# A change to a kernel

A Trainium2 kernel in raw Bass. Each change is traced through the code before it is run; then its result is given, and at the end why.

## The inputs

The reference program's inputs, by name, type and shape:

~~~text
L0_attn_X: float32 [8, 512, 128]
L0_attn_W_q: float32 [256, 128]
L0_attn_W_k: float32 [256, 128]
L0_attn_W_v: float32 [256, 128]
L0_attn_W_o: float32 [128, 256]
L0_attn_lambda_q1: float32 [16, 8]
L0_attn_lambda_k1: float32 [16, 8]
L0_attn_lambda_q2: float32 [16, 8]
L0_attn_lambda_k2: float32 [16, 8]
L0_attn_rms_scale: float32 [16]
L0_ffn_routing_token: float32 [128]
L0_ffn_gamma_light: float32 [128]
L0_ffn_w1_light: float32 [128, 64]
L0_ffn_b1_light: float32 [64]
L0_ffn_w2_light: float32 [64, 128]
L0_ffn_b2_light: float32 [128]
L0_ffn_gamma_heavy: float32 [128]
L0_ffn_w1_heavy: float32 [128, 512]
L0_ffn_b1_heavy: float32 [512]
L0_ffn_w2_heavy: float32 [512, 128]
L0_ffn_b2_heavy: float32 [128]
~~~

## The kernel

This version passes the check below. Parts that the changes do not touch are left out, as marked.

~~~python
from contextlib import ExitStack
import concourse.bass as bass
from concourse import mybir
F32 = mybir.dt.float32
BF16 = mybir.dt.bfloat16
U32 = mybir.dt.uint32
ALU = mybir.AluOpType
ACT = mybir.ActivationFunctionType
AX = mybir.AxisListType
P = 128
B = 8
N = 512
D = 128
H = 16
DH = 8
QB = N // P
TILES = B * QB
D2 = 2 * DH * H
COMBOS = 2 * H
PAIRS = H // 2
SPLITS = 6
Q_PARTS = (0, 1, 2, 0, 1, 0)
K_PARTS = (0, 0, 0, 1, 1, 2)
KR = SPLITS * DH
KM = KR + 3
HV = 2 * DH + 1
LIGHT = 64
HEAVY = 512
HC = HEAVY // P
TOPK = 128
ITERS = 50
K_ROUTE = 8.0
REBASE = 10
CLIP = 60.0
LN_EPS = 1e-5
NEG = -1.0e30
CUT = -87.3365
SCALE = float(DH) ** -0.5
GROUPS = 5
REBASES = -(-(ITERS - 1) // REBASE)
LAMBDA_INIT = 0.8
LN2 = 0.6931471805599453
LOG_K = 2.0794415416798357
REBASES = -(-(ITERS - 1) // REBASE)
LAMBDA_INIT = 0.8
LN2 = 0.6931471805599453
LOG_K = 2.0794415416798357
REBASES = -(-(ITERS - 1) // REBASE)
LAMBDA_INIT = 0.8
LN2 = 0.6931471805599453
LOG_K = 2.0794415416798357
REBASES = -(-(ITERS - 1) // REBASE)
LAMBDA_INIT = 0.8
LN2 = 0.6931471805599453
LOG_K = 2.0794415416798357
REBASES = -(-(ITERS - 1) // REBASE)
LAMBDA_INIT = 0.8
LN2 = 0.6931471805599453
LOG_K = 2.0794415416798357
REBASES = -(-(ITERS - 1) // REBASE)
LAMBDA_INIT = 0.8
LN2 = 0.6931471805599453
LOG_K = 2.0794415416798357
REBASES = -(-(ITERS - 1) // REBASE)
LAMBDA_INIT = 0.8
LN2 = 0.6931471805599453
LOG_K = 2.0794415416798357
REBASES = -(-(ITERS - 1) // REBASE)
LAMBDA_INIT = 0.8
LN2 = 0.6931471805599453
LOG_K = 2.0794415416798357
LOG_SHIFT = 32
class Chain:
    def __init__(self, engine, done, start=0):
        self.engine, self.done, self.start, self.n = engine, done, start, 0
    def __call__(self, instruction):
        self.n += 1
        instruction.then_inc(self.done, 1)
        self.engine.wait_ge(self.done, self.start + self.n)
class Chain:
    def __init__(self, engine, done, start=0):
        self.engine, self.done, self.start, self.n = engine, done, start, 0
    def __call__(self, instruction):
        self.n += 1
        instruction.then_inc(self.done, 1)
        self.engine.wait_ge(self.done, self.start + self.n)
class Chain:
    def __init__(self, engine, done, start=0):
        self.engine, self.done, self.start, self.n = engine, done, start, 0
    def __call__(self, instruction):
        self.n += 1
        instruction.then_inc(self.done, 1)
        self.engine.wait_ge(self.done, self.start + self.n)
class Chain:
    def __init__(self, engine, done, start=0):
        self.engine, self.done, self.start, self.n = engine, done, start, 0
    def __call__(self, instruction):
        self.n += 1
        instruction.then_inc(self.done, 1)
        self.engine.wait_ge(self.done, self.start + self.n)
class Chain:
    def __init__(self, engine, done, start=0):
        self.engine, self.done, self.start, self.n = engine, done, start, 0
    def __call__(self, instruction):
        self.n += 1
        instruction.then_inc(self.done, 1)
        self.engine.wait_ge(self.done, self.start + self.n)
class Chain:
    def __init__(self, engine, done, start=0):
        self.engine, self.done, self.start, self.n = engine, done, start, 0
    def __call__(self, instruction):
        self.n += 1
        instruction.then_inc(self.done, 1)
        self.engine.wait_ge(self.done, self.start + self.n)
class Chain:
    def __init__(self, engine, done, start=0):
        self.engine, self.done, self.start, self.n = engine, done, start, 0
    def __call__(self, instruction):
        self.n += 1
        instruction.then_inc(self.done, 1)
        self.engine.wait_ge(self.done, self.start + self.n)
class Chain:
    def __init__(self, engine, done, start=0):
        self.engine, self.done, self.start, self.n = engine, done, start, 0
    def __call__(self, instruction):
        self.n += 1
        instruction.then_inc(self.done, 1)
        self.engine.wait_ge(self.done, self.start + self.n)
def program(nc, X, Wq, Wk, Wv, Wo, lq1, lk1, lq2, lk2, rms_scale, route, g_l, w1_l, b1_l, w2_l, b2_l,
            g_h, w1_h, b1_h, w2_h, b2_h, out):
    ctx = ExitStack()
    with ctx:
        ctx.enter_context(nc.allow_non_contiguous_dma("small vectors and rearranged scratch"))
        def sb(name, shape, dt=F32):
            return ctx.enter_context(nc.sbuf_tensor(name, shape, dt))
        def sem(name):
            return ctx.enter_context(nc.semaphore(name))
        q_dram = nc.dram_tensor("q_scratch", (B, COMBOS, KM, N), BF16, kind="Internal").ap()
        k_dram = nc.dram_tensor("k_scratch", (B, COMBOS, KR, N), BF16, kind="Internal").ap()
        v_dram = nc.dram_tensor("v_scratch", (B, P, PAIRS, QB * 2 * HV), F32, kind="Internal").ap()
        u_dram = nc.dram_tensor("u_scratch", (TILES, P), F32, kind="Internal").ap()
        ident = sb("ident", [P, P])
        ident_bf = sb("ident_bf", [P, P], BF16)
        causal_bf = sb("causal_bf", [P, P], BF16)
        eps_col = sb("eps_col", [P, 1])
        shift_col = sb("shift_col", [P, 1])
        w_rows = sb("w_rows", [P, 8, P])
        w_qkv = sb("w_qkv", [P, 6, P])
        w_o = sb("w_o", [P, 2, P])
        o_scale = sb("o_scale", [P, 1])
        lam_in = sb("lam_in", [P, 4, H * DH])
        lam_prod = sb("lam_prod", [P, 2, H * DH])
        lam_sum = sb("lam_sum", [P, 2, H])
        coef = sb("coef", [P, H, 2])
# ... lines 155 to 162 left out
        x = sb("x", [P, TILES, D])
        attn = sb("attn", [P, B, QB, H, 2 * DH])
        st = sb("st", [P, TILES, 6])
        mv = sb("mv", [P, TILES, 2])
        ve = sb("ve", [P, TILES])
        lg = sb("lg", [P, TILES])
        rs = sb("rs", [P, TILES])
        tn = sb("tn", [P, TILES])
        psum = ctx.enter_context(nc.psum_tensor("psum", [P, 8, N], F32))
# ... lines 172 to 182 left out
        def dve_chain(dve):
            return Chain(dve, s_dve, dve_steps[0])
        def newton(dve, link, y, v, t):
            link(nc.vector.tensor_tensor(t, y, y, ALU.mult))
            link(nc.vector.tensor_tensor(t, t, v, ALU.mult))
            link(nc.vector.tensor_scalar(t, t, -0.5, 1.5, ALU.mult, ALU.add))
            link(nc.vector.tensor_tensor(y, y, t, ALU.mult))
        def row_stats(dve, link, src):
            for i in range(TILES):
                ins = nc.vector.bn_stats(st[:, i, :], src(i))
            link(ins)
            for i in range(TILES):
                ins = nc.vector.bn_aggr(mv[:, i, :], st[:, i, :])
            link(ins)
            link(nc.vector.tensor_scalar(ve[:, :], mv[:, :, 1], LN_EPS, None, ALU.add))
        W_DMAS = [0]
        with nc.Block() as block:
            @block.sync
            def _(sp):
                for b in range(B):
                    sp.dma_start(x[:, b * QB:(b + 1) * QB, :],
                                 X[b].rearrange("(t p) d -> p t d", p=P)).then_inc(s_x, 16)
                row = lambda v: v.rearrange("(a n) -> a n", a=1)
                col = lambda v: v.rearrange("(d a) -> d a", a=1)
                loads = [(w_rows[:, 2 * w + t, :], W[t * P:(t + 1) * P, :])
                         for w, W in enumerate((Wq, Wk, Wv)) for t in range(2)]
                loads += [(w_rows[:, 6 + t, :], Wo[:, t * P:(t + 1) * P]) for t in range(2)]
                loads += [(o_scale[r * 2 * DH:(r + 1) * 2 * DH, :], col(rms_scale)) for r in range(P // (2 * DH))]
                loads += [(lam_in[:, i, :], L.rearrange("h d -> (h d)").rearrange("(a n) -> a n", a=1)
                           .to_broadcast([P, H * DH])) for i, L in enumerate((lq1, lq2, lk1, lk2))]
                loads += [(route_row[:, :], row(route).to_broadcast([P, D])),
                          (w1[:, 0:LIGHT], w1_l), (w1[:, LIGHT:], w1_h),
                          (gam[:, 0:1], col(g_l)), (gam[:, 1:2], col(g_h)),
                          (b1c[0:LIGHT, 0:1], col(b1_l)), (b1c[:, 1:], b1_h.rearrange("(c p) -> p c", p=P)),
                          (w2h[:, :, :], w2_h.rearrange("(c p) d -> p c d", p=P)), (w2l[:, :], w2_l),
                          (b2[:, 0, :], row(b2_l).to_broadcast([P, D])),
                          (b2[:, 1, :], row(b2_h).to_broadcast([P, D]))]
                for dst, src in loads:
                    sp.dma_start(dst, src).then_inc(s_w, 16)
                W_DMAS[0] = 16 * len(loads)
            @block.gpsimd
            def _(pool):
                nc.gpsimd.memset(ident[:, :], 0.0).then_inc(s_const, 1)
                nc.gpsimd.memset(ident_bf[:, :], 0.0).then_inc(s_const, 1)
                nc.gpsimd.memset(causal_bf[:, :], 0.0).then_inc(s_const, 1)
                nc.gpsimd.memset(eps_col[:, :], LN_EPS).then_inc(s_const, 1)
                nc.gpsimd.memset(shift_col[:, :], 0.5 * LOG_SHIFT * LN2).then_inc(s_const, 1)
                pool.wait_ge(s_const, 5)
                for tile, op, fill in ((ident, ALU.not_equal, 1.0), (ident_bf, ALU.not_equal, 1.0),
                                       (causal_bf, ALU.is_ge, NEG)):
                    nc.gpsimd.affine_select(out=tile[:, :], in_=tile[:, :], compare_op=op, fill=fill, base=0,
                                            pattern=[[-1, P]], channel_multiplier=1).then_inc(s_const, 1)
            @block.tensor
            def _(pe):
                pe.wait_ge(s_const, 8)
                pe.wait_ge(s_w, W_DMAS[0])
                for i in range(8):
                    ins = nc.tensor.transpose(psum[:, i // 4, (i % 4) * P:(i % 4 + 1) * P], w_rows[:, i, :], ident[:, :])
                ins.then_inc(s_wt, 1)
            @block.vector
            def _(dve):
                link = dve_chain(dve)
                dve.wait_ge(s_w, W_DMAS[0])
                link(nc.vector.tensor_tensor(lam_prod[:, :, :], lam_in[:, 0:2, :], lam_in[:, 2:4, :], ALU.mult))
                nc.vector.tensor_reduce(lam_sum[:, :, :], lam_prod[:, :, :].rearrange("p a (h d) -> p a h d", d=DH),
                                        AX.X, ALU.add).then_inc(s_stat, 1)
                link(nc.vector.tensor_scalar(o_scale[:, :], o_scale[:, :], 1.0 - LAMBDA_INIT, None, ALU.mult))
                nc.vector.tensor_scalar(w1g[:, 0:LIGHT], w1[:, 0:LIGHT], gam[:, 0:1], None, ALU.mult)
                nc.vector.tensor_scalar(w1g[:, LIGHT:], w1[:, LIGHT:], gam[:, 1:2], None, ALU.mult)
                dve.wait_ge(s_wt, 1)
                nc.vector.tensor_copy(w_qkv[:, :, :].rearrange("p a n -> p (a n)"),
                                      psum[:, 0:2, :].rearrange("p a n -> p (a n)")[:, 0:6 * P])
                nc.vector.tensor_scalar(w_o[:, :, :], psum[:, 1, 2 * P:4 * P].rearrange("p (a n) -> p a n", a=2),
                                        o_scale[:, 0:1], None, ALU.mult)
                dve.wait_ge(s_x, 16 * B)
                row_stats(dve, link, lambda i: x[:, i, :])
                nc.vector.memset(coef[:, :, 0], 1.0).then_inc(s_stat, 1)
                dve.wait_ge(s_exp0, 2)
                newton(dve, link, rs[:, :], ve[:, :], tn[:, :])
                link(nc.vector.tensor_tensor(coef[:, :, 1], lam_sum[:, 1, :], lam_sum[:, 0, :], ALU.subtract))
                link(nc.vector.tensor_scalar(coef[:, :, 1], coef[:, :, 1], -LAMBDA_INIT, None, ALU.add))
                dve_steps[0] += link.n
            @block.scalar
            def _(act):
                act.wait_ge(s_stat, 1)
                nc.scalar.activation(lam_sum[:, :, :], lam_sum[:, :, :], ACT.Exp).then_inc(s_exp0, 1)
                act.wait_ge(s_stat, 2)
                nc.scalar.activation(lg[:, :], ve[:, :], ACT.Ln).then_inc(s_log, 1)
                act.wait_ge(s_log, 1)
                nc.scalar.activation(rs[:, :], lg[:, :], ACT.Exp, scale=-0.5).then_inc(s_exp0, 1)
        s_xn = sem("s_xn")
        s_xt = sem("s_xt")
        s_xtc = sem("s_xtc")
        s_proj = sem("s_proj")
        s_hi = sem("s_hi")
        s_res = sem("s_res")
        s_mid = sem("s_mid")
        s_res2 = sem("s_res2")
        s_low = sem("s_low")
        s_vp = sem("s_vp")
        s_v = sem("s_v")
        s_ones = sem("s_ones")
        s_zrow = sem("s_zrow")
        s_zout = sem("s_zout")
        s_qk_out = sem("s_qk_out")
        s_v_out = sem("s_v_out")
        QK_OUT = 2 * SPLITS * 2 * 16
        with ExitStack() as local:
            def tmp(name, shape, dt=F32):
                return local.enter_context(nc.sbuf_tensor(name, shape, dt))
            xn = tmp("xn", [P, 2, QB, D])
            xn_t = tmp("xn_t", [P, 2, N])
            parts = tmp("parts", [P, 4, 3, N], BF16)
            res = tmp("res", [P, 4, N])
            v_out = tmp("v_out", [P, PAIRS, QB, 2, HV])
            zrow = tmp("zrow", [COMBOS, (KM - KR) * N], BF16)
            block = local.enter_context(nc.Block())
            @block.gpsimd
            def _(pool):
                nc.gpsimd.memset(v_out[:, :, :, :, :], 1.0).then_inc(s_ones, 1)
                nc.gpsimd.memset(zrow[:, :], 0.0).then_inc(s_zrow, 1)
                with pool.Fori(0, B) as b:
                    for i in range(4):
                        pool.wait_ge(s_res, 4 * b + i + 1)
                        pool.sem_inc(s_pool_go, 1)
                        nc.gpsimd.tensor_copy(parts[:, i, 1, :], res[:, i, :]).then_inc(s_mid, 1)
                        pool.wait_ge(s_mid, 4 * b + i + 1)
                        nc.gpsimd.tensor_tensor(parts[:, i, 2, :], res[:, i, :], parts[:, i, 1, :],
                                                ALU.subtract).then_inc(s_low, 1)
            @block.vector
            def _(dve):
                with dve.Fori(0, B) as b:
                    for t in range(QB):
                        i = b * QB + t
                        nc.vector.tensor_scalar(xn[:, 0, t, :], x[:, i, :], mv[:, i, 0:1], rs[:, bass.ds(i, 1)],
                                                ALU.subtract, ALU.mult).then_inc(s_xn, 1)
                    for i in range(4):
                        dve.wait_ge(s_hi, 4 * b + i + 1)
                        nc.vector.tensor_tensor(res[:, i, :], psum[:, 1 + i, :], parts[:, i, 0, :],
                                                ALU.subtract).then_inc(s_res, 1)
                    for t in range(QB):
                        if t == 0:
                            dve.wait_ge(s_ones, 1)
                        dve.wait_ge(s_vp, QB * b + (t | 1) + 1)
                        nc.vector.tensor_copy(
                            v_out[:, :, t, :, 0:2 * DH],
                            psum[:, 5 + t // 2, (t % 2) * D2:(t % 2 + 1) * D2]
                            .rearrange("p (a h d) -> p a h d", a=PAIRS, h=2)).then_inc(s_v, 1)
                    dve.wait_ge(s_qk_out, QK_OUT * (b + 1))
                    dve.wait_ge(s_v_out, 16 * (b + 1))
            @block.tensor
            def _(pe):
                with pe.Fori(0, B) as b:
                    pe.wait_ge(s_xn, QB * (b + 1))
                    for t in range(QB):
                        ins = nc.tensor.transpose(psum[:, 0, t * P:(t + 1) * P], xn[:, 0, t, :], ident[:, :])
                    ins.then_inc(s_xt, 1)
                    pe.wait_ge(s_xtc, b + 1)
                    for i in range(4):
                        nc.tensor.matmul(psum[:, 1 + i, :], w_qkv[:, i, :], xn_t[:, 0, :],
                                         start=True, stop=True).then_inc(s_proj, 1)
                    for t in range(QB):
                        nc.tensor.matmul(psum[:, 5 + t // 2, (t % 2) * D2:(t % 2 + 1) * D2],
                                         xn_t[:, 0, t * P:(t + 1) * P],
                                         w_qkv[:, 4:6, :].rearrange("p a n -> p (a n)"),
                                         start=True, stop=True).then_inc(s_vp, 1)
                    pe.wait_ge(s_res, 4 * (b + 1))
                    pe.wait_ge(s_v, QB * (b + 1))
            @block.scalar
            def _(act):
                with act.Fori(0, B) as b:
                    act.wait_ge(s_xt, b + 1)
                    nc.scalar.copy(xn_t[:, 0, :], psum[:, 0, :]).then_inc(s_xtc, 1)
                    for i in range(4):
                        act.wait_ge(s_proj, 4 * b + i + 1)
                        nc.scalar.copy(parts[:, i, 0, :], psum[:, 1 + i, :]).then_inc(s_hi, 1)
                    act.wait_ge(s_qk_out, QK_OUT * (b + 1))
            @block.sync
            def _(sp):
                sp.wait_ge(s_zrow, 1)
                for b in range(B):
                    sp.dma_start(q_dram[b, :, KR:KM, :], zrow[:, :].rearrange("c (r n) -> c r n", n=N))\
                      .then_inc(s_zout, 16)
                with sp.Fori(0, B) as b:
                    sp.wait_ge(s_low, 4 * (b + 1))
                    for which, dram, order in ((0, q_dram, Q_PARTS), (1, k_dram, K_PARTS)):
                        for j, part in enumerate(order):
                            for t in range(2):
                                sp.dma_start(dram[b, t * H:(t + 1) * H, j * DH:(j + 1) * DH, :],
                                             parts[:, 2 * which + t, part, :]).then_inc(s_qk_out, 16)
                    sp.wait_ge(s_v, QB * (b + 1))
                    sp.dma_start(v_dram[b], v_out[:, :, :, :, :].rearrange("p a t h v -> p a (t h v)"))\
                      .then_inc(s_v_out, 16)
                sp.wait_ge(s_qk_out, QK_OUT * B)
                sp.wait_ge(s_v_out, 16 * B)
                sp.wait_ge(s_zout, 16 * B)
        s_load = [sem(f"s_load{p}") for p in range(PAIRS)]
        s_vload = [sem(f"s_vload{p}") for p in range(PAIRS)]
        s_mrow = [sem(f"s_mrow{p}") for p in range(PAIRS)]
        s_kones = sem("s_kones")
        s_score = sem("s_score")
        s_prob = sem("s_prob")
        s_masked = sem("s_masked")
        s_pv = sem("s_pv")
        s_pvc = sem("s_pvc")
        s_ot = sem("s_ot")
        s_oh = sem("s_oh")
        s_rec = sem("s_rec")
        s_recl = sem("s_recl")
        s_o = sem("s_o")
        s_max = sem("s_max")
        s_maxr = sem("s_maxr")
        s_msplit = sem("s_msplit")
        s_mchain = sem("s_mchain")
        s_mt = sem("s_mt")
        s_mtc = sem("s_mtc")
        s_zero = sem("s_zero")
        EXP_BANK, RING, PV_BANK, OT_BANK = (0, 2), (4, 5), 6, 7
        MAX_AHEAD = PAIRS - 2
        ROWS_AHEAD = MAX_AHEAD - 1
        GROUP_CELLS = (
            ((0, 0, 0, 0), (1, 0, 1, 0)),
            ((2, 0, 0, 0), (3, 0, 1, 0)),
            ((0, 1, 0, 0), (0, 3, 0, 384), (1, 1, 1, 0), (1, 3, 1, 384)),
            ((2, 1, 0, 0), (2, 3, 0, 384), (3, 1, 1, 0), (3, 3, 1, 384)),
            ((0, 2, 0, 0), (1, 2, 0, 256), (2, 2, 1, 0), (3, 2, 1, 256)))
        MAX_TILES = tuple((3, (c,)) for c in range(4)) + tuple((2, (c,)) for c in range(4)) \
            + ((1, (0, 1)), (1, (2, 3)), (0, (0, 1, 2, 3)))
        MT = len(MAX_TILES)
        SLOT_TILES = (2, 2, 2, 3, 2)
        def pair_at(b, p, shift):
            row, pair = b + (p + shift) // PAIRS, (p + shift) % PAIRS
            if isinstance(row, int) and not 0 <= row < B:
                return None
            return row, pair, PAIRS * row + pair
        def positive(count):
            return not isinstance(count, int) or count > 0
        with ExitStack() as local:
            def tmp(name, shape, dt=F32):
                return local.enter_context(nc.sbuf_tensor(name, shape, dt))
            q_st = tmp("q_st", [P, 2 * PAIRS, N], BF16)
            k_st = tmp("k_st", [P, COMBOS, N], BF16)
            v_aug = tmp("v_aug", [P, PAIRS, QB * 2 * HV])
            probs = tmp("probs", [P, 2, GROUPS, 2, N])
            nmax = tmp("nmax", [P, 2, QB, 4])
            nres = tmp("nres", [P, 2, QB, 4])
            nparts = tmp("nparts", [P, 2, QB, 4, 3], BF16)
            nrow = tmp("nrow", [12, 2, N], BF16)
            o_t = tmp("o_t", [P, N])
            recip = tmp("recip", [P, QB, 4])
            o_half = tmp("o_half", [P, 2, QB, 4, 2 * DH])
            block = local.enter_context(nc.Block())
            def rows(pair, c):
                return 64 * (c % 2), 2 * pair + c // 2
            def over_rows(engine, body):
                body(0)
                with engine.Fori(1, B - 1) as b:
                    body(b)
                body(B - 1)
            @block.sync
            def _(sp):
                def load(at):
                    b, p, _ = at
                    for half in range(2):
                        src = slice(4 * p + half, 4 * p + half + 3, 2)
                        sp.dma_start(q_st[64 * half:64 * half + KM, 2 * p:2 * p + 2, :],
                                     q_dram[b, src].rearrange("s r n -> r s n")).then_inc(s_load[p], 16)
                        sp.dma_start(k_st[64 * half:64 * half + KR, src, :],
                                     k_dram[b, src].rearrange("s r n -> r s n")).then_inc(s_load[p], 16)
                def load_v(at):
                    b, p, _ = at
                    sp.dma_start(v_aug[:, p, :], v_dram[b, :, p, :]).then_inc(s_vload[p], 16)
                def max_rows(at):
                    _, p, n = at
                    sp.wait_ge(s_mtc, n + 1)
                    for c in range(4):
                        r0, s = rows(p, c)
                        sp.dma_start(q_st[r0 + KR:r0 + KM, s, :], nrow[3 * c:3 * c + 3, p % 2, :])\
                          .then_inc(s_mrow[p], 16)
                def body(b):
                    for p in range(PAIRS):
                        n = PAIRS * b + p
                        at = pair_at(b, p, ROWS_AHEAD)
                        if at:
                            max_rows(at)
                        prev = pair_at(b, p, -1)
                        at = pair_at(b, p, PAIRS - 1)
                        if prev and at:
                            sp.wait_ge(s_pv, prev[2] + 1)
                            load_v(at)
                        at = pair_at(b, p, PAIRS)
                        if at:
                            sp.wait_ge(s_score, GROUPS * (n + 1))
                            load(at)
                sp.wait_ge(s_kones, 4)
                for p in range(PAIRS):
                    load((0, p, p))
                    load_v((0, p, p))
                for p in range(ROWS_AHEAD):
                    max_rows((0, p, p))
                over_rows(sp, body)
            @block.gpsimd
            def _(pool):
                nc.gpsimd.memset(q_st[:, :, :].bitcast(U32), 0).then_inc(s_kones, 1)
                nc.gpsimd.memset(k_st[:, :, :].bitcast(U32), 0).then_inc(s_kones, 1)
                pool.wait_ge(s_kones, 2)
                for half in range(2):
                    nc.gpsimd.memset(k_st[64 * half:64 * half + 64, half::2, :], 1.0).then_inc(s_kones, 1)
                def split_max(at):
                    _, p, n = at
                    pool.wait_ge(s_maxr, MT * (n + 1))
                    if positive(n - 1):
                        pool.wait_ge(s_mt, n - 1)
                    pool.sem_inc(s_pool_go, 1)
                    link = Chain(pool, s_mchain, 4 * n)
                    a, r, o = nmax[:, p % 2], nres[:, p % 2], nparts[:, p % 2]
                    link(nc.gpsimd.tensor_copy(o[:, :, :, 0], a))
                    link(nc.gpsimd.tensor_tensor(r, a, o[:, :, :, 0], ALU.subtract))
                    pool.sem_inc(s_pool_go, 1)
                    link(nc.gpsimd.tensor_copy(o[:, :, :, 1], r))
                    link(nc.gpsimd.tensor_tensor(r, r, o[:, :, :, 1], ALU.subtract))
                    pool.sem_inc(s_pool_go, 1)
                    nc.gpsimd.tensor_copy(o[:, :, :, 2], r).then_inc(s_msplit, 1)
                def mask(n, p, g):
                    pool.wait_ge(s_prob, GROUPS * n + g + 1)
                    cells = probs[:, p % 2, g]
                    if g < 2:
                        views = (cells[:, :, 0:P],)
                    elif g < 4:
                        views = (cells[:, :, 0:P], cells[:, :, 3 * P:4 * P])
                    else:
                        views = (cells.rearrange("p a (k n) -> p (a k) n", n=2 * P)[:, :, 0:P],)
                    pool.sem_inc(s_pool_go, 1)
                    for v in views:
                        ins = nc.gpsimd.affine_select(out=v, in_=v, compare_op=ALU.is_ge, fill=0.0, base=0,
                                                      pattern=[[0, v.shape[1]], [1, P]], channel_multiplier=-1)
                    ins.then_inc(s_masked, 1)
                def join(at):
                    b, p, n = at
                    pool.wait_ge(s_oh, n + 1)
                    oh = o_half[:, p % 2].rearrange("p t (h a) d -> p t h a d", a=2)
                    nc.gpsimd.tensor_tensor(attn[:, b, :, 2 * p:2 * p + 2, :], oh[:, :, :, 0, :], oh[:, :, :, 1, :],
                                            ALU.add).then_inc(s_o, 1)
                def body(b):
                    for p in range(PAIRS):
                        n = PAIRS * b + p
                        for g in range(GROUPS):
                            mask(n, p, g)
                            at = pair_at(b, p, -2)
                            if g == 0 and at:
                                join(at)
                            at = pair_at(b, p, MAX_AHEAD - 1)
                            if g == 1 and at and (at[2] if isinstance(at[2], int) else MAX_AHEAD) >= MAX_AHEAD:
                                split_max(at)
                for n in range(MAX_AHEAD):
                    split_max((0, n, n))
                over_rows(pool, body)
                for shift in (-2, -1):
                    join(pair_at(B, 0, shift) or pair_at(B - 1, 0, PAIRS + shift))
            @block.tensor
            def _(pe):
# ... lines 544 to 572 left out
                def scores(b, p, g):
# ... lines 574 to 583 left out
                    ins.then_inc(s_score, 1)
                def values(at, part):
                    b, p, n = at
                    if part == 0:
# ... lines 588 to 603 left out
                def out_transpose(at):
# ... lines 605 to 608 left out
                    m = n + 1 + ROWS_AHEAD
                    pe.wait_ge(s_mtc, min(m + 1, PAIRS * B) if isinstance(m, int) else m + 1)
                    for t in range(QB):
                        ins = nc.tensor.transpose(psum[:, OT_BANK, t * P:(t + 1) * P], o_t[:, t * P:(t + 1) * P],
                                                  ident[:, :])
                    ins.then_inc(s_ot, 1)
                def body(b):
                    for p in range(PAIRS):
                        prev = pair_at(b, p, -1)
                        ahead = pair_at(b, p, MAX_AHEAD)
                        k = 0
                        for g in range(GROUPS):
                            scores(b, p, g)
                            if prev and g in (1, 2, 3):
                                values(prev, g - 1)
                            for _ in range(SLOT_TILES[g]):
                                if ahead:
                                    max_tile(ahead, k)
                                    k += 1
                            if g == 2 and pair_at(b, p, ROWS_AHEAD):
                                max_transpose(pair_at(b, p, ROWS_AHEAD))
                        if prev:
                            out_transpose(prev)
# ... lines 632 to 643 left out
            def _(act):
                def rows_copy(at):
                    _, p, n = at
                    act.wait_ge(s_mt, n + 1)
                    if positive(n - 1):
                        b = at[0]
                        if p >= 2:
                            act.wait_ge(s_mrow[p - 2], 64 * (b + 1))
                        else:
                            act.wait_ge(s_mrow[PAIRS - 2 + p], 64 * b)
                    nc.scalar.copy(nrow[:, p % 2, :], psum[:, OT_BANK, :].bitcast(BF16)[0:12, 0:N]).then_inc(s_mtc, 1)
                def pv_copy(at):
                    _, p, n = at
                    act.wait_ge(s_pv, n + 1)
                    if positive(n):
                        act.wait_ge(s_ot, n)
                    nc.scalar.copy(o_t[:, :], psum[:, PV_BANK, :]).then_inc(s_pvc, 1)
                def body(b):
                    for p in range(PAIRS):
                        n = PAIRS * b + p
                        for g in range(GROUPS):
                            act.wait_ge(s_score, GROUPS * n + g + 1)
                            if g == 0 and positive(n - 1):
                                act.wait_ge(s_pv, n - 1)
                            base = EXP_BANK[(GROUPS * p + g) % 2]
                            nc.scalar.activation(probs[:, p % 2, g], psum[:, base:base + 2, :], ACT.Exp,
                                                 scale=SCALE).then_inc(s_prob, 1)
                            if g == 2 and pair_at(b, p, ROWS_AHEAD):
                                rows_copy(pair_at(b, p, ROWS_AHEAD))
                            if g == 3 and pair_at(b, p, -1):
                                pv_copy(pair_at(b, p, -1))
                for n in range(ROWS_AHEAD):
                    rows_copy((0, n, n))
                over_rows(act, body)
                pv_copy((B - 1, PAIRS - 1, PAIRS * B - 1))
            @block.vector
            def _(dve):
                def max_tile(at, k):
# ... lines 682 to 688 left out
                    nc.vector.tensor_reduce(nmax[:, p % 2, qb, combos[0]:combos[-1] + 1],
                                            bank[:, 0:len(combos) * w].rearrange("p (a n) -> p a n", n=w),
                                            AX.X, ALU.max, negate=True).then_inc(s_maxr, 1)
                def normalise(at):
                    _, p, n = at
                    dve.wait_ge(s_ot, n + 1)
                    ot = psum[:, OT_BANK, :].rearrange("p (t c v) -> p t c v", t=QB, c=4)
                    nc.vector.reciprocal(recip[:, :, :], ot[:, :, :, 2 * DH]).then_inc(s_rec, 1)
                    dve.wait_ge(s_rec, n + 1)
                    cf = coef[:, 2 * p:2 * p + 2, :].rearrange("p h a -> p (h a)")[:, None, :].to_broadcast([P, QB, 4])
# ... lines 699 to 702 left out
                    nc.vector.tensor_tensor(o_half[:, p % 2], ot[:, :, :, 0:2 * DH],
                                            recip[:, :, :, None].to_broadcast([P, QB, 4, 2 * DH]),
                                            ALU.mult).then_inc(s_oh, 1)
                def body(b):
                    for p in range(PAIRS):
                        ahead = pair_at(b, p, MAX_AHEAD)
                        k = 0
                        for g in range(GROUPS):
                            for _ in range(SLOT_TILES[g]):
                                if ahead:
                                    max_tile(ahead, k)
                                    k += 1
                            if g == 0 and pair_at(b, p, -2):
                                normalise(pair_at(b, p, -2))
# ... lines 717 to 734 left out
        HR = B * QB * H
        with ExitStack() as local:
            def tmp(name, shape, dt=F32):
                return local.enter_context(nc.sbuf_tensor(name, shape, dt))
# ... lines 739 to 745 left out
            @block.gpsimd
            def _(pool):
                for b in range(B):
                    if b >= 2:
                        pool.wait_ge(s_ss, b - 1)
                    nc.gpsimd.tensor_tensor(sq[:, b % 2], attn[:, b], attn[:, b], ALU.mult).then_inc(s_sq, 1)
                pool.wait_ge(s_hn, 1)
                for b in range(B):
                    r = hy[:, b * QB * H:(b + 1) * QB * H].rearrange("p (t h) -> p t h", t=QB)
                    nc.gpsimd.tensor_tensor(attn[:, b], attn[:, b],
                                            r[:, :, :, None].to_broadcast([P, QB, H, 2 * DH]),
                                            ALU.mult).then_inc(s_hng, 1)
            @block.scalar
            def _(act):
                act.wait_ge(s_ss, B + 1)
                nc.scalar.activation(hy[:, :], hv[:, :], ACT.Ln).then_inc(s_hl, 1)
                act.wait_ge(s_hl, 1)
                nc.scalar.activation(hy[:, :], hy[:, :], ACT.Exp, scale=-0.5).then_inc(s_hr, 1)
                for b in range(B):
                    act.wait_ge(s_at, b + 1)
                    if b >= 2:
                        act.wait_ge(s_op, b - 1)
                    base = 4 * (b % 2)
                    nc.scalar.copy(a_t[:, b % 2], psum[:, base:base + 2, :]).then_inc(s_atc, 1)
                act.wait_ge(s_ln, 1)
                nc.scalar.activation(lg[:, :], ve[:, :], ACT.Ln).then_inc(s_hl, 1)
                act.wait_ge(s_hl, 2)
                nc.scalar.activation(rs[:, :], lg[:, :], ACT.Exp, scale=-0.5).then_inc(s_hr, 1)
            @block.tensor
            def _(pe):
                for b in range(B):
                    base = 4 * (b % 2)
                    pe.wait_ge(s_hng, b + 1)
                    if b >= 2:
                        pe.wait_ge(s_atc, b - 1)
                    for k in range(2):
                        for t in range(QB):
                            ins = nc.tensor.transpose(psum[:, base + k, t * P:(t + 1) * P],
                                                      attn[:, b, t].rearrange("p h d -> p (h d)")[:, k * P:(k + 1) * P],
                                                      ident[:, :])
                    ins.then_inc(s_at, 1)
                    pe.wait_ge(s_atc, b + 1)
                    if b >= 2:
                        pe.wait_ge(s_opc, b - 1)
                    for t in range(QB):
                        for k in range(2):
                            ins = nc.tensor.matmul(psum[:, base + 2, t * P:(t + 1) * P],
                                                   a_t[:, b % 2, k, t * P:(t + 1) * P], w_o[:, k, :],
                                                   start=(k == 0), stop=(k == 1))
                    ins.then_inc(s_op, 1)
            @block.vector
            def _(dve):
                link = dve_chain(dve)
                for b in range(B):
                    dve.wait_ge(s_sq, b + 1)
                    nc.vector.tensor_reduce(hv[:, b * QB * H:(b + 1) * QB * H],
                                            sq[:, b % 2].rearrange("p t h d -> p (t h) d"),
                                            AX.X, ALU.add).then_inc(s_ss, 1)
                dve.wait_ge(s_ss, B)
                nc.vector.tensor_scalar(hv[:, :], hv[:, :], 1.0 / (2 * DH), LN_EPS, ALU.mult, ALU.add)\
                  .then_inc(s_ss, 1)
                dve.wait_ge(s_hr, 1)
                link(nc.vector.tensor_tensor(ht[:, :], hy[:, :], hy[:, :], ALU.mult))
                link(nc.vector.tensor_tensor(ht[:, :], ht[:, :], hv[:, :], ALU.mult))
                link(nc.vector.tensor_scalar(ht[:, :], ht[:, :], -0.5, 1.5, ALU.mult, ALU.add))
                nc.vector.tensor_tensor(hy[:, :], hy[:, :], ht[:, :], ALU.mult).then_inc(s_hn, 1)
                for b in range(B):
                    dve.wait_ge(s_op, b + 1)
                    nc.vector.tensor_copy(ao[:, b * QB:(b + 1) * QB, :].rearrange("p t d -> p (t d)"),
                                          psum[:, 4 * (b % 2) + 2, :]).then_inc(s_opc, 1)
                dve.wait_ge(s_opc, B)
                row_stats(dve, link, lambda i: ao[:, i, :])
                nc.vector.memset(tn[:, :], 0.0).then_inc(s_ln, 1)
                dve.wait_ge(s_hr, 2)
                newton(dve, link, rs[:, :], ve[:, :], tn[:, :])
                for i in range(TILES):
                    ins = nc.vector.tensor_scalar(ao[:, i, :], ao[:, i, :], mv[:, i, 0:1], rs[:, i:i + 1],
                                                  ALU.subtract, ALU.mult)
                link(ins)
                link(nc.vector.tensor_tensor(x[:, :, :], x[:, :, :], ao[:, :, :], ALU.add))
                dve_steps[0] += link.n
# ... lines 827 to 847 left out
        with ExitStack() as local:
            def tmp(name, shape, dt=F32):
                return local.enter_context(nc.sbuf_tensor(name, shape, dt))
# ... lines 851 to 875 left out
            HID_BANKS = (1, 2, 3, 4)
            @block.scalar
            def _(act):
                act.wait_ge(s_l2, 1)
                nc.scalar.activation(lg[:, :], ve[:, :], ACT.Ln).then_inc(s_f1, 1)
                act.wait_ge(s_f1, 1)
                nc.scalar.activation(rs[:, :], lg[:, :], ACT.Exp, scale=-0.5).then_inc(s_f2, 1)
                act.wait_ge(s_l2, 2)
                nc.scalar.activation(lg[:, :], ss[:, :], ACT.Ln, scale=float(2 ** LOG_SHIFT)).then_inc(s_f1, 1)
# ... lines 885 to 896 left out
                for r in range(REBASES):
# ... lines 898 to 900 left out
                    nc.scalar.activation(ts[:, :], tt[:, :], ACT.Ln).then_inc(s_ra, 1)
                act.wait_ge(s_r, 2 + 2 * REBASES)
                nc.scalar.activation(e[:, :], z[:, :], ACT.Exp).then_inc(s_ra, 1)
                for b in range(B):
# ... lines 905 to 913 left out
                act.wait_ge(s_f1, 3)
                nc.scalar.activation(rs[:, :], lg[:, :], ACT.Exp, scale=-0.5).then_inc(s_f2, 1)
            @block.tensor
            def _(pe):
                pe.wait_ge(s_fy, 1)
                nc.tensor.transpose(psum[0:TILES, 7, 0:P], u_col[:, :], ident[:, :]).then_inc(s_tu, 1)
                for b in range(B):
                    pe.wait_ge(s_xr, b + 1)
# ... lines 922 to 927 left out
                    for c in range(1 + HC):
# ... lines 929 to 933 left out
                        nc.tensor.matmul(psum[0:m, HID_BANKS[n % 4], :], w1g[:, w0:w0 + m], xr_t[:, b % 2, :],
                                         start=True, stop=True).then_inc(s_hid, 1)
                    pe.wait_ge(s_gelu, (1 + HC) * (b + 1))
                    if b >= 1:
# ... lines 938 to 951 left out
            @block.gpsimd
            def _(pool):
                for b in range(B):
                    pool.wait_ge(s_ft, b + 1)
            @block.sync
            def _(sp):
                sp.wait_ge(s_tuc, 1)
                sp.dma_start(u_dram[:, :], u_t[:, :]).then_inc(s_udma, 16)
                sp.wait_ge(s_udma, 16)
                sp.dma_start(u[:, :], u_dram.rearrange("(b t) p -> b (t p)", b=B)).then_inc(s_udma, 16)
                for b in range(B):
                    sp.wait_ge(s_fin, b + 1)
                    sp.dma_start(out[b].rearrange("(t p) d -> p t d", p=P), heavy[:, b * QB:(b + 1) * QB, :])\
                      .then_inc(s_out, 16)
                sp.wait_ge(s_out, 16 * B)
            @block.vector
            def _(dve):
# ... lines 969 to 1017 left out
                nc.vector.tensor_scalar(z[:, :], u[:, :], beta[:, 0:1], 0.0, ALU.subtract, ALU.min).then_inc(s_r, 1)
                dve.wait_ge(s_r, 2 + 2 * REBASES)
                link(nc.vector.tensor_scalar(key[:, 0, :], z[:, :], CUT, None, ALU.max))
                for k in range(TOPK // 8):
# ... lines 1022 to 1024 left out
                link(nc.vector.tensor_scalar(sel[:, :], key[:, (TOPK // 8) % 2, :], 1.5 * CUT, None, ALU.is_lt))
                dve.wait_ge(s_ra, 3 + 2 * REBASES)
                link(nc.vector.tensor_scalar(f[:, :], e[:, :], -1.0, 1.0, ALU.mult, ALU.add))
                link(nc.vector.tensor_tensor(e[:, :], e[:, :], f[:, :], ALU.add))
# ... lines 1029 to 1062 left out
_INS = ['L0_attn_X', 'L0_attn_W_q', 'L0_attn_W_k', 'L0_attn_W_v', 'L0_attn_W_o', 'L0_attn_lambda_q1',
# ... lines 1064 to 1067 left out
def kernel(**inputs):
# ... lines 1069 to 1074 left out
    for name in _INS:
        a = _np.ascontiguousarray(inputs[name])
        arrays[f"in_{name}_dram"] = a
        args.append(nc.dram_tensor(f"in_{name}_dram", a.shape, _mybir.dt.from_np(a.dtype), kind="ExternalInput").ap())
    args.append(nc.dram_tensor("out_0_dram", (B, N, D), F32, kind="ExternalOutput").ap())
# ... lines 1080 to 1083 left out
~~~

## The check

Each version is built for the chip and then run in the instruction-level simulator with its race detector on. The run must end, and the outputs must be finite and agree with the reference within bounds. A version can fail by a data race, a semaphore race, a deadlock, NaN or inf, wrong values, a read of memory that it has not written, or a refusal by the build. The simulator fills memory that was never written with NaN and refuses most reads of bytes that still belong to an earlier tile.

## Change 1, to the kernel above

~~~diff
--- before.py
+++ after.py
@@ -19,8 +19,6 @@
 COMBOS = 2 * H
 PAIRS = H // 2
 SPLITS = 6
-Q_PARTS = (0, 1, 2, 0, 1, 0)
-K_PARTS = (0, 0, 0, 1, 1, 2)
 KR = SPLITS * DH
 KM = KR + 3
 HV = 2 * DH + 1
@@ -37,34 +35,6 @@
 CUT = -87.3365
 SCALE = float(DH) ** -0.5
 GROUPS = 5
-REBASES = -(-(ITERS - 1) // REBASE)
-LAMBDA_INIT = 0.8
-LN2 = 0.6931471805599453
-LOG_K = 2.0794415416798357
-REBASES = -(-(ITERS - 1) // REBASE)
-LAMBDA_INIT = 0.8
-LN2 = 0.6931471805599453
-LOG_K = 2.0794415416798357
-REBASES = -(-(ITERS - 1) // REBASE)
-LAMBDA_INIT = 0.8
-LN2 = 0.6931471805599453
-LOG_K = 2.0794415416798357
-REBASES = -(-(ITERS - 1) // REBASE)
-LAMBDA_INIT = 0.8
-LN2 = 0.6931471805599453
-LOG_K = 2.0794415416798357
-REBASES = -(-(ITERS - 1) // REBASE)
-LAMBDA_INIT = 0.8
-LN2 = 0.6931471805599453
-LOG_K = 2.0794415416798357
-REBASES = -(-(ITERS - 1) // REBASE)
-LAMBDA_INIT = 0.8
-LN2 = 0.6931471805599453
-LOG_K = 2.0794415416798357
-REBASES = -(-(ITERS - 1) // REBASE)
-LAMBDA_INIT = 0.8
-LN2 = 0.6931471805599453
-LOG_K = 2.0794415416798357
 REBASES = -(-(ITERS - 1) // REBASE)
 LAMBDA_INIT = 0.8
 LN2 = 0.6931471805599453
@@ -284,97 +254,154 @@
         s_ones = sem("s_ones")
         s_zrow = sem("s_zrow")
         s_zout = sem("s_zout")
-        s_qk_out = sem("s_qk_out")
-        s_v_out = sem("s_v_out")
-        QK_OUT = 2 * SPLITS * 2 * 16
+        s_qk_out = [sem(f"s_qk_out{s}") for s in range(2)]
+        s_v_out = [sem(f"s_v_out{s}") for s in range(2)]
+        Q_RUNS = ((0, 3), (0, 2), (0, 1))
+        K_RUNS = ((0, 3), (1, 2), (2, 1))
+        QK_OUT = 2 * 2 * 3 * 16
+        def slot(i, part):
+            return part if i < 2 else 2 - part
+        def positive(count):
+            return not isinstance(count, int) or count > 0
+        def over_row_pairs(engine, body):
+            for s in range(2):
+                body(0, s, True)
+            with engine.Fori(1, B // 2 - 1) as j:
+                for s in range(2):
+                    body(j, s, True)
+            for s in range(2):
+                body(B // 2 - 1, s, s == 0)
         with ExitStack() as local:
             def tmp(name, shape, dt=F32):
                 return local.enter_context(nc.sbuf_tensor(name, shape, dt))
             xn = tmp("xn", [P, 2, QB, D])
             xn_t = tmp("xn_t", [P, 2, N])
-            parts = tmp("parts", [P, 4, 3, N], BF16)
+            parts = tmp("parts", [P, 2, 4, 3, N], BF16)
             res = tmp("res", [P, 4, N])
-            v_out = tmp("v_out", [P, PAIRS, QB, 2, HV])
+            v_out = tmp("v_out", [P, 2, PAIRS, QB, 2, HV])
             zrow = tmp("zrow", [COMBOS, (KM - KR) * N], BF16)
             block = local.enter_context(nc.Block())
             @block.gpsimd
             def _(pool):
-                nc.gpsimd.memset(v_out[:, :, :, :, :], 1.0).then_inc(s_ones, 1)
+                nc.gpsimd.memset(v_out[:, :, :, :, :, :], 1.0).then_inc(s_ones, 1)
                 nc.gpsimd.memset(zrow[:, :], 0.0).then_inc(s_zrow, 1)
-                with pool.Fori(0, B) as b:
+                def body(j, s, _):
+                    b = 2 * j + s
                     for i in range(4):
-                        pool.wait_ge(s_res, 4 * b + i + 1)
+                        pool.wait_ge(s_mid, 4 * b + i + 1)
                         pool.sem_inc(s_pool_go, 1)
-                        nc.gpsimd.tensor_copy(parts[:, i, 1, :], res[:, i, :]).then_inc(s_mid, 1)
-                        pool.wait_ge(s_mid, 4 * b + i + 1)
-                        nc.gpsimd.tensor_tensor(parts[:, i, 2, :], res[:, i, :], parts[:, i, 1, :],
+                        nc.gpsimd.tensor_tensor(parts[:, s, i, slot(i, 2), :], res[:, i, :], parts[:, s, i, 1, :],
                                                 ALU.subtract).then_inc(s_low, 1)
+                over_row_pairs(pool, body)
             @block.vector
             def _(dve):
-                with dve.Fori(0, B) as b:
+                def normed(b, s):
                     for t in range(QB):
                         i = b * QB + t
-                        nc.vector.tensor_scalar(xn[:, 0, t, :], x[:, i, :], mv[:, i, 0:1], rs[:, bass.ds(i, 1)],
+                        m, r = (mv[:, i, 0:1], rs[:, i:i + 1]) if isinstance(i, int) else \
+                            (mv[:, i, 0:1], rs[:, bass.ds(i, 1)])
+                        nc.vector.tensor_scalar(xn[:, s, t, :], x[:, i, :], m, r,
                                                 ALU.subtract, ALU.mult).then_inc(s_xn, 1)
+                def body(j, s, more):
+                    b = 2 * j + s
+                    if more:
+                        if positive(b):
+                            dve.wait_ge(s_xt, b)
+                        normed(b + 1, 1 - s)
                     for i in range(4):
                         dve.wait_ge(s_hi, 4 * b + i + 1)
-                        nc.vector.tensor_tensor(res[:, i, :], psum[:, 1 + i, :], parts[:, i, 0, :],
+                        if positive(b):
+                            dve.wait_ge(s_low, 4 * b + i - 3)
+                        nc.vector.tensor_tensor(res[:, i, :], psum[:, 1 + i, :], parts[:, s, i, slot(i, 0), :],
                                                 ALU.subtract).then_inc(s_res, 1)
                     for t in range(QB):
                         if t == 0:
-                            dve.wait_ge(s_ones, 1)
+                            if isinstance(b, int) and b == 0:
+                                dve.wait_ge(s_ones, 1)
+                            if positive(j):
+                                dve.wait_ge(s_v_out[s], 16 * j)
                         dve.wait_ge(s_vp, QB * b + (t | 1) + 1)
                         nc.vector.tensor_copy(
-                            v_out[:, :, t, :, 0:2 * DH],
+                            v_out[:, s, :, t, :, 0:2 * DH],
                             psum[:, 5 + t // 2, (t % 2) * D2:(t % 2 + 1) * D2]
                             .rearrange("p (a h d) -> p a h d", a=PAIRS, h=2)).then_inc(s_v, 1)
-                    dve.wait_ge(s_qk_out, QK_OUT * (b + 1))
-                    dve.wait_ge(s_v_out, 16 * (b + 1))
+                normed(0, 0)
+                over_row_pairs(dve, body)
             @block.tensor
             def _(pe):
-                with pe.Fori(0, B) as b:
+                def transposed(b, s):
                     pe.wait_ge(s_xn, QB * (b + 1))
                     for t in range(QB):
-                        ins = nc.tensor.transpose(psum[:, 0, t * P:(t + 1) * P], xn[:, 0, t, :], ident[:, :])
+                        ins = nc.tensor.transpose(psum[:, 0, t * P:(t + 1) * P], xn[:, s, t, :], ident[:, :])
                     ins.then_inc(s_xt, 1)
+                def body(j, s, more):
+                    b = 2 * j + s
                     pe.wait_ge(s_xtc, b + 1)
                     for i in range(4):
-                        nc.tensor.matmul(psum[:, 1 + i, :], w_qkv[:, i, :], xn_t[:, 0, :],
+                        if positive(b):
+                            pe.wait_ge(s_res, 4 * b + i - 3)
+                        nc.tensor.matmul(psum[:, 1 + i, :], w_qkv[:, i, :], xn_t[:, s, :],
                                          start=True, stop=True).then_inc(s_proj, 1)
+                    if more:
+                        transposed(b + 1, 1 - s)
                     for t in range(QB):
+                        if positive(b) and t % 2 == 0:
+                            pe.wait_ge(s_v, QB * b + t - 2)
                         nc.tensor.matmul(psum[:, 5 + t // 2, (t % 2) * D2:(t % 2 + 1) * D2],
-                                         xn_t[:, 0, t * P:(t + 1) * P],
+                                         xn_t[:, s, t * P:(t + 1) * P],
                                          w_qkv[:, 4:6, :].rearrange("p a n -> p (a n)"),
                                          start=True, stop=True).then_inc(s_vp, 1)
-                    pe.wait_ge(s_res, 4 * (b + 1))
-                    pe.wait_ge(s_v, QB * (b + 1))
+                transposed(0, 0)
+                over_row_pairs(pe, body)
             @block.scalar
             def _(act):
-                with act.Fori(0, B) as b:
+                def copied(b, s):
                     act.wait_ge(s_xt, b + 1)
-                    nc.scalar.copy(xn_t[:, 0, :], psum[:, 0, :]).then_inc(s_xtc, 1)
+                    if positive(b - 1):
+                        act.wait_ge(s_vp, QB * (b - 1))
+                    nc.scalar.copy(xn_t[:, s, :], psum[:, 0, :]).then_inc(s_xtc, 1)
+                def middle(b, s, i):
+                    act.wait_ge(s_res, 4 * b + i + 1)
+                    nc.scalar.copy(parts[:, s, i, 1, :], res[:, i, :]).then_inc(s_mid, 1)
+                def body(j, s, more):
+                    b = 2 * j + s
+                    if positive(j):
+                        act.wait_ge(s_qk_out[s], QK_OUT * j)
                     for i in range(4):
                         act.wait_ge(s_proj, 4 * b + i + 1)
-                        nc.scalar.copy(parts[:, i, 0, :], psum[:, 1 + i, :]).then_inc(s_hi, 1)
-                    act.wait_ge(s_qk_out, QK_OUT * (b + 1))
+                        nc.scalar.copy(parts[:, s, i, slot(i, 0), :], psum[:, 1 + i, :]).then_inc(s_hi, 1)
+                        if i > 0:
+                            middle(b, s, i - 1)
+                    if more:
+                        copied(b + 1, 1 - s)
+                    middle(b, s, 3)
+                copied(0, 0)
+                over_row_pairs(act, body)
             @block.sync
             def _(sp):
                 sp.wait_ge(s_zrow, 1)
                 for b in range(B):
                     sp.dma_start(q_dram[b, :, KR:KM, :], zrow[:, :].rearrange("c (r n) -> c r n", n=N))\
                       .then_inc(s_zout, 16)
-                with sp.Fori(0, B) as b:
-                    sp.wait_ge(s_low, 4 * (b + 1))
-                    for which, dram, order in ((0, q_dram, Q_PARTS), (1, k_dram, K_PARTS)):
-                        for j, part in enumerate(order):
-                            for t in range(2):
-                                sp.dma_start(dram[b, t * H:(t + 1) * H, j * DH:(j + 1) * DH, :],
-                                             parts[:, 2 * which + t, part, :]).then_inc(s_qk_out, 16)
+                def body(j, s, _):
+                    b = 2 * j + s
+                    for which, dram, runs in ((0, q_dram, Q_RUNS), (1, k_dram, K_RUNS)):
+                        for t in range(2):
+                            i = 2 * which + t
+                            sp.wait_ge(s_low, 4 * b + i + 1)
+                            first_row = 0
+                            for first, count in runs:
+                                sp.dma_start(dram[b, t * H:(t + 1) * H, 0:KR, :]
+                                             .rearrange("c (d j) n -> c d j n", j=SPLITS)[:, :, first_row:first_row + count, :],
+                                             parts[:, s, i, first:first + count, :]).then_inc(s_qk_out[s], 16)
+                                first_row += count
                     sp.wait_ge(s_v, QB * (b + 1))
-                    sp.dma_start(v_dram[b], v_out[:, :, :, :, :].rearrange("p a t h v -> p a (t h v)"))\
-                      .then_inc(s_v_out, 16)
-                sp.wait_ge(s_qk_out, QK_OUT * B)
-                sp.wait_ge(s_v_out, 16 * B)
+                    sp.dma_start(v_dram[b], v_out[:, s].rearrange("p a t h v -> p a (t h v)"))\
+                      .then_inc(s_v_out[s], 16)
+                over_row_pairs(sp, body)
+                for s in range(2):
+                    sp.wait_ge(s_qk_out[s], QK_OUT * B // 2)
+                    sp.wait_ge(s_v_out[s], 16 * B // 2)
                 sp.wait_ge(s_zout, 16 * B)
         s_load = [sem(f"s_load{p}") for p in range(PAIRS)]
         s_vload = [sem(f"s_vload{p}") for p in range(PAIRS)]
@@ -415,8 +442,6 @@
             if isinstance(row, int) and not 0 <= row < B:
                 return None
             return row, pair, PAIRS * row + pair
-        def positive(count):
-            return not isinstance(count, int) or count > 0
         with ExitStack() as local:
             def tmp(name, shape, dt=F32):
                 return local.enter_context(nc.sbuf_tensor(name, shape, dt))
~~~

### Trace

1. Hunks in order.
 - Constants: `Q_PARTS`, `K_PARTS` and seven repeated constant groups go.
 - Semaphores: `s_qk_out` and `s_v_out` become two each; `Q_RUNS`, `K_RUNS`, `slot`, `over_row_pairs` are new; `QK_OUT` is redefined and `positive` is now defined here.
 - Tiles: `parts` and `v_out` gain a slot dimension of 2.
 - Pool: the middle copy leaves.
 - DVE: normalisation runs one row ahead; the waits change.
 - PE: transposes run one row ahead, in bank 0; new waits guard banks 1-6.
 - ACT: middle copies arrive; `xn_t` alternates.
 - SP: 12 stores a row instead of 24, and new row order in `q_dram`, `k_dram`.
 - `positive` leaves its later place.

2. Names. One group of `REBASES` to `LOG_K` remains. `Q_PARTS` and `K_PARTS` had their only printed reader in the replaced SP loop. `positive` is now defined earlier in the same function, so later readers find it.

3. Do the new runs carry the same products? For q, `slot` is the part, so runs give 0,1,2,0,1,0. For k, slot = 2-part: run (0,3) gives parts 2,1,0; (1,2) gives 1,0; (2,1) gives 0. Pairs are (0,2),(1,1),(2,0),(0,1),(1,0),(0,0). The old pairs were (0,0),(1,0),(2,0),(0,1),(1,1),(0,2): the same set. Row index becomes 6d+j in both tensors, and `first_row` goes 0,3,5, covering 6. A contraction over all rows is unchanged except for summation order. The lines of `scores` and `max_tile` that slice rows are left out. The zeroed rows KR to KM are still written, and the loads still take KM and KR rows.

4. DMA shapes. Destination [16, 8, count, 512], source [128, count, 512]: partition c*8+d maps to (c,d), in the same flat order. The old pair was [16,8,512] against [128,512], so a 128-partition source already met a split head dimension. The q region stops at row 48 and does not meet the zero rows. Element counts agree for counts 3, 2 and 1.

5. Row coverage. `over_row_pairs` gives j=0: rows 0,1; Fori(1,3): rows 2..5; j=3: rows 6,7, with `more` false only at row 7. Row 0 is prepared by `normed(0, 0)`, `transposed(0, 0)`, `copied(0, 0)`; body b prepares b+1.

6. `xn`: can DVE overwrite a row still being transposed? Row b+1 reuses the slot of row b-1, and `dve.wait_ge(s_xt, b)` means rows 0..b-1 are transposed. At b=1 it waits 1 before rewriting slot 0. At row 6 it waits 6, so row 5 is out of slot 1. PE's `s_xn` wait is 4(b+1), from one in-order engine.

7. Bank 0 and `xn_t`. PE body b waits `s_xtc` b+1 before `transposed(b + 1`, so ACT has read bank 0. ACT `copied(b+1)` rewrites the slot of row b-1 after `s_vp` 4b, all value matmuls of rows 0..b-1; projections of those rows precede them in PE program order, and matmuls complete in order. For row 1 no wait exists, and slot 1 is fresh. For row 2 the wait is 4.

8. Banks 1-4. Projection (b,i) waits `s_res` 4b+i-3 = 4(b-1)+i+1: DVE finished with that bank for row b-1, and DVE itself waited `s_hi`, so ACT's read came earlier too. At b=1, i=0 the value is 1. ACT and DVE reads of one bank are serialised by `s_hi`.

9. Banks 5-6. At t=0 the wait is 4b-2 (row 1: 2), so both halves of bank 5 were copied; at t=2 it is 4b. DVE's `(t | 1) + 1` waits until both matmuls of the bank finish. Two `start=True` groups share a bank on disjoint columns, and neither accumulates further, so cleared bits lose nothing, as the Trainium skill's PSUM page describes.

10. `res`. DVE waits `s_low` 4b+i-3, Pool's last use in row b-1; Pool waited `s_mid`, after ACT's read. Pool no longer waits `s_res`, but ACT's `middle` does before incrementing `s_mid`, which carries the order.

11. `parts`. ACT waits `s_qk_out[s]` 192j before rewriting a slot: 2*2*3 = 12 stores of 16. At row 2 it waits 192, exactly row 0's stores. Could later increments in the same semaphore meet it? Row 2's stores need `s_low` of row 2, which follows this very wait. DVE and Pool reads of the old slot precede those stores through `s_low`. Middle always uses slot 1; hi and low use 0 and 2, swapped for k on every user.

12. `v_out`. DVE waits `s_v_out[s]` 16j; row 2 waits 16, row 0's store. Columns of ones are filled in both slots by the memset; DVE waits `s_ones` in row 0 and later rows follow in its program. SP's finals are 768 and 64, four rows each.

13. Is there a cycle? ACT's `middle(b, s, 3)` follows `copied(b+1)`, which needs `transposed(b+1)`. PE issues that after projection (b,3) and before the value matmuls; it needs `normed(b+1)`, placed at the head of DVE body b. PE reaches projection (b,3) with `s_res` (b-1,3) only. DVE res (b,0) needs `s_low` (b-1,0), which ACT and Pool supply in row b-1. ACT's hi (b,0) needs row b-2's stores, fed by finished middle and low parts. Last row: `more` is false, and ACT goes straight to middle 3. Every edge points to earlier work, so it drains.

14. Operands. ACT may read fp32 SBUF and write bf16 SBUF; the rounding is what Pool did. Pool's `tensor_tensor` keeps its dtypes and touches no PSUM. `parts` grows from 12288 to 24576 bytes and `v_out` from 4352 to 8704; this phase's locals total about 52 KiB, under the next phase's `probs`, `k_st` and `q_st` alone (88 KiB).

15. Does `v_out[:, :, :, :, :, :]` exceed an operand's dimensions? It shows five free dimensions, one more than before, over a fully contiguous region that is one run of 2176 elements. The Trainium skill describes a 4-D operand layout; whether contiguous dimensions are joined in lowering is not printed. This stays a build risk, not a proven fault.

16. Weighing. No unordered access, wrong count or cycle follows from the printed lines. The riskiest new access is ACT's reuse of `parts[:, s]`, closed by `act.wait_ge(s_qk_out[s], QK_OUT * j)`. The residual risks are the memset's dimensions and unseen row slices. The forecast is that this version passes.

Verdict before the run: it passes the check (chance of passing: 79 in 100).

### Result

The version passed the check.

## Why change 1 passed

A near version failed with a semaphore race:

~~~text
SemaphoreRace: Activation (I-8849) waits for semaphore $124 s_qk_out >= 192, which can be met by SP (I-1008) (incremented it to 16), SP (I-1009) (incremented it to 32), SP (I-1010) (incremented it to 48), SP (I-1012) (incremented it to 64), SP (I-1013) (incremented it to 80), SP (I-1014) (incremented it to 96), SP (I-1016) (incremented it to 112), SP (I-1017) (incremented it to 128), SP (I-1018) (incremented it to 144), SP (I-1020) (incremented it to 160), SP (I-1021) (incremented it to 176), SP (I-1022) (incremented it to 192) and also by SP (I-1021) (incremented it to 176), SP (I-1022) (incremented it to 192), SP (I-1026) (incremented it to 208), SP (I-1027) (incremented it to 224), SP (I- [cut]
~~~

From that version to this one (the hunks that bear on the fault; 3 others are left out):

~~~diff
--- before.py
+++ after.py
@@ -255,6 +255,6 @@
         s_zrow = sem("s_zrow")
         s_zout = sem("s_zout")
-        s_qk_out = sem("s_qk_out")
-        s_v_out = sem("s_v_out")
+        s_qk_out = [sem(f"s_qk_out{s}") for s in range(2)]
+        s_v_out = [sem(f"s_v_out{s}") for s in range(2)]
         Q_RUNS = ((0, 3), (0, 2), (0, 1))
         K_RUNS = ((0, 3), (1, 2), (2, 1))
@@ -266,10 +266,10 @@
         def over_row_pairs(engine, body):
             for s in range(2):
-                body(s, s, True)
+                body(0, s, True)
             with engine.Fori(1, B // 2 - 1) as j:
                 for s in range(2):
-                    body(2 * j + s, s, True)
+                    body(j, s, True)
             for s in range(2):
-                body(B - 2 + s, s, s == 0)
+                body(B // 2 - 1, s, s == 0)
         with ExitStack() as local:
             def tmp(name, shape, dt=F32):
@@ -317,6 +319,6 @@
                             if isinstance(b, int) and b == 0:
                                 dve.wait_ge(s_ones, 1)
-                            if positive(b - 1):
-                                dve.wait_ge(s_v_out, 16 * (b - 1))
+                            if positive(j):
+                                dve.wait_ge(s_v_out[s], 16 * j)
                         dve.wait_ge(s_vp, QB * b + (t | 1) + 1)
                         nc.vector.tensor_copy(
@@ -361,7 +364,8 @@
                     act.wait_ge(s_res, 4 * b + i + 1)
                     nc.scalar.copy(parts[:, s, i, 1, :], res[:, i, :]).then_inc(s_mid, 1)
-                def body(b, s, more):
-                    if positive(b - 1):
-                        act.wait_ge(s_qk_out, QK_OUT * (b - 1))
+                def body(j, s, more):
+                    b = 2 * j + s
+                    if positive(j):
+                        act.wait_ge(s_qk_out[s], QK_OUT * j)
                     for i in range(4):
                         act.wait_ge(s_proj, 4 * b + i + 1)
@@ -380,21 +384,23 @@
                     sp.dma_start(q_dram[b, :, KR:KM, :], zrow[:, :].rearrange("c (r n) -> c r n", n=N))\
                       .then_inc(s_zout, 16)
-                def body(b, s, _):
+                def body(j, s, _):
+                    b = 2 * j + s
                     for which, dram, runs in ((0, q_dram, Q_RUNS), (1, k_dram, K_RUNS)):
                         for t in range(2):
                             i = 2 * which + t
                             sp.wait_ge(s_low, 4 * b + i + 1)
-                            j = 0
+                            first_row = 0
                             for first, count in runs:
                                 sp.dma_start(dram[b, t * H:(t + 1) * H, 0:KR, :]
-                                             .rearrange("c (d j) n -> c d j n", j=SPLITS)[:, :, j:j + count, :],
-                                             parts[:, s, i, first:first + count, :]).then_inc(s_qk_out, 16)
-                                j += count
+                                             .rearrange("c (d j) n -> c d j n", j=SPLITS)[:, :, first_row:first_row + count, :],
+                                             parts[:, s, i, first:first + count, :]).then_inc(s_qk_out[s], 16)
+                                first_row += count
                     sp.wait_ge(s_v, QB * (b + 1))
                     sp.dma_start(v_dram[b], v_out[:, s].rearrange("p a t h v -> p a (t h v)"))\
-                      .then_inc(s_v_out, 16)
+                      .then_inc(s_v_out[s], 16)
                 over_row_pairs(sp, body)
-                sp.wait_ge(s_qk_out, QK_OUT * B)
-                sp.wait_ge(s_v_out, 16 * B)
+                for s in range(2):
+                    sp.wait_ge(s_qk_out[s], QK_OUT * B // 2)
+                    sp.wait_ge(s_v_out[s], 16 * B // 2)
                 sp.wait_ge(s_zout, 16 * B)
         s_load = [sem(f"s_load{p}") for p in range(PAIRS)]
~~~

The easiest break is ACT's reuse of `parts` slot 0 for row 2 while row 0's stores still read it. The passing line is `act.wait_ge(s_qk_out[s], QK_OUT * j)`: 192 on the slot's own semaphore, which is row 0's 12 stores of 16.

Row 2's stores also increment that semaphore, but each first waits on `s_low` of row 2. That follows this very wait through ACT's copies, DVE and Pool, so only row 0 can meet 192.

The near version had one `s_qk_out` and waited `QK_OUT * (b - 1)`, also 192 for row 2. Row 1's stores never depend on that wait, nor on the completion of row 0's stores. The message lists the twelve increments up to I-1022 (192) and a second set that includes I-1026 (208) and I-1027 (224), likely row 1's.

The message shows the checker's rule for a wait that counts DMA increments: an increment that the wait did not count must be ordered after the wait or after the increments that it counted. The Trainium skill's DMA page gives the chip's reason: a DMA's engines finish independently, so with one semaphore a later DMA's early completions can fill an earlier one's count.

`s_v_out[s]` with `16 * j` mends the same pattern for `v_out`; the printed message does not reach it. Behaviour on a chip: not run.

The trace in hindsight. Step 11 decided it: it asked whether later increments could meet the 192 and closed that with `s_low` of row 2. Step 12 gave the matching `v_out` wait. Neither spelled out that row 1 is kept out by having its own semaphore, which is what the near version lacked.

Step 13 is false in "with `s_res` (b-1,3) only": PE also waits `pe.wait_ge(s_xtc, b + 1)`. ACT supplies that in `copied`, ahead of row b's body, so no cycle follows.

The result settles step 15's doubt for this build and simulator: the five-free-dimension memset was accepted. Step 3's doubt about unseen row slices, which rests on the left-out lines of `scores` and `max_tile`, is settled as far as the checked outputs go.

To carry over. When stores of a double-buffered tile are allowed to run a row ahead, check for each reuse wait whether the other slot's stores increment the same semaphore without being ordered after the wait or after the increments it counts; here one semaphore per slot makes the count mean that slot's own stores.
